# A change to a kernel

A Trainium2 kernel in raw Bass. Each change is traced through the code before it is run; then its result is given, and at the end why.

## The inputs

From the reference program:

~~~python
kernel_name = 'mk_recurrent_d1_jaxref_r8_88a42d'
~~~

The reference program's inputs, by name, type and shape:

~~~text
L0_attn_hidden_states: float32 [8, 512, 256]
L0_attn_Wq: float32 [256, 32, 64]
L0_attn_bq: float32 [32, 64]
L0_attn_Wk: float32 [256, 8, 64]
L0_attn_bk: float32 [8, 64]
L0_attn_Wv: float32 [256, 8, 64]
L0_attn_bv: float32 [8, 64]
L0_attn_Wo: float32 [32, 64, 256]
L0_attn_bo: float32 [256]
L0_attn_sinks: float32 [32]
L0_ffn_weight: float32 [256, 256]
L0_ffn_weight_scale: float32 []
L0_ffn_bias: float32 [256]
~~~

## The kernel

This version passes the check below. Parts that the changes do not touch are left out, as marked.

~~~python
from contextlib import ExitStack
import numpy as np
import concourse.bass as bass
import concourse.mybir as mybir
F32 = mybir.dt.float32
F32R = mybir.dt.float32r
BF16 = mybir.dt.bfloat16
U32 = mybir.dt.uint32
ALU = mybir.AluOpType
ACT = mybir.ActivationFunctionType
AX = mybir.AxisListType
P = 128
BATCH, SEQ, M = 8, 512, 256
HEADS, KV, D = 32, 8, 64
GROUP = HEADS // KV
TILES = SEQ // P
KT = M // P
HALF = D // 2
QUAD = P // HALF
QUADS = KV // QUAD
STEPS = BATCH * KV
NR = 2 * GROUP
DV = D + 1
V_SLOTS = KV + 1
W_K, W_V, W_Q = 0, QUADS * 2 * P, QUADS * 2 * P + KV * D
# ... lines 26 to 28 left out
SCALE = D ** -0.25
# ... lines 30 to 41 left out
FIRST_CHUNKS = KT
Q_IN = 16 * 2
K_IN = 16 * 6
BLOCKS = [[k for k in (t - 1, t + 1, t) if 0 <= k < TILES] for t in range(TILES)]
FIRST = [sum(len(b) for b in BLOCKS[:t]) for t in range(TILES + 1)]
CUT = [sum(len(b) - 1 for b in BLOCKS[:t]) for t in range(TILES + 1)]
NB, NCUT = FIRST[-1], CUT[-1]
def upto(eng, sem, count):
    if count > 0:
        eng.wait_ge(sem, count)
def stand_apart(eng, passed):
    eng.sem_inc(passed, 1)
def back(step, q, n):
    return (step, q - n) if q >= n else (step - 1, q - n + TILES)
def real(step):
    return 0 <= step < STEPS
def window(q):
# ... lines 59 to 77 stand in the diff
                           out):
    x_t = x.rearrange("b (t p) m -> b p t m", p=P)
    out_t = out.rearrange("b (t p) m -> b p t m", p=P)
    with ExitStack() as ctx:
        def sb(name, shape, dt):
            return ctx.enter_context(nc.sbuf_tensor(name, shape, dt))
        w_hi = sb("w_hi", [P, KT, W_ALL], F32R)
        w_lo = sb("w_lo", [P, KT, W_ALL], F32R)
        wo_hi = sb("wo_hi", [P, KV * KT * M], F32R)
        wo_lo = sb("wo_lo", [P, KV * KT * M], F32R)
        ffn_hi = sb("ffn_hi", [P, KT * M], F32R)
        ffn_lo = sb("ffn_lo", [P, KT * M], F32R)
        q_bias = sb("q_bias", [P, 2 * KV], F32)
        k_bias = sb("k_bias", [P, 2 * QUADS], F32)
        v_bias = sb("v_bias", [P, KV * D], F32)
        ffn_bias = sb("ffn_bias", [P, M], F32)
        out_bias = sb("out_bias", [P, M], F32)
# ... lines 95 to 117 left out
        absmax = sb("absmax", [P, BATCH], F32)
# ... lines 119 to 131 left out
        qT_full = sb("qT_full", [P, 2, GROUP, SEQ], F32R)
        qT_high = sb("qT_high", [P, 2, GROUP, SEQ], F32R)
        kT_high = sb("kT_high", [P, 3, SEQ], F32R)
        kT_low = sb("kT_low", [P, 3, SEQ], F32R)
        v = sb("v", [P, V_SLOTS, TILES, DV], F32)
        neg_parts = sb("neg_parts", [P, 2, 2, NR], F32R)
        turned_rows = sb("turned_rows", [NR, 2 * P], F32)
        junk = sb("junk", [P, 2, 3 * P], BF16)
        row_max = sb("row_max", [P, 2, 2, GROUP], F32)
        neg_max = sb("neg_max", [P, 2, GROUP], F32)
        sink_arg = sb("sink_arg", [P, 2, 2, GROUP], F32)
        sink_exp = sb("sink_exp", [P, 2, TILES, GROUP], F32)
        stage = sb("stage", [P, 2 * CHUNK], F32)
        prob = stage[:, 0:NP * GROUP * P].rearrange("p (s n) -> p s n", s=NP)
        den = sb("den", [P, GROUP], F32)
        rden = sb("rden", [P, GROUP], F32)
        o_norm = sb("o_norm", [P, GROUP, D], F32)
# ... lines 149 to 153 left out
        score = [bank(f"score{i}") for i in range(2)]
        pv_bank = bank("pv_bank")
        acc = [bank(f"acc{i}") for i in range(2)]
        pv = pv_bank[:, 0:GROUP * DV].rearrange("p (h d) -> p h d", h=GROUP)
# ... lines 158 to 162 left out
        s_rows_in = sem("rows_in")
        s_ones_ready = sem("ones_ready")
# ... lines 165 to 204 left out
        s_odd_done = sem("odd_done")
        s_rope = sem("rope")
# ... lines 207 to 222 left out
        s_max_rows_done = sem("max_rows_done")
        s_max_pe = sem("max_pe")
        s_max_done = sem("max_done")
        s_small_self = sem("small_self")
        s_mh_done = sem("mh_done")
# ... lines 228 to 263 left out
        def _(sp):
            def load_x(m):
                if m >= 3:
                    sp.wait_ge(s_ln_done, m - 1)
                buf, got, _ = first_x(m)
                sp.dma_start(buf[:, :, :], x_t[m]).then_inc(got, 16)
            def load_chunk(n):
                if n >= 2:
                    sp.wait_ge(s_w_lo_done, n - 1)
                sp.dma_start(staged(n), chunks[n][0]).then_inc(stage_in[n % 2], 16)
            def keys_in(t):
                quad, r = t // QUAD, slice(t % QUAD, P, QUAD)
                sp.wait_ge(s_k_lo, 2 * quad + 2)
                upto(sp, s_score_pe, NB * (t - 2))
                upto(sp, s_kT_in, K_IN * t)
                for row, part in ((0, k_first_hi), (HALF, k_second_hi), (D, k_first_hi), (D + HALF, k_second_hi)):
                    sp.dma_start(kT_high[row:row + HALF, t % 3, :].bitcast(F32), part[r, :]).then_inc(s_kT_in, 16)
                for row, part in ((0, k_first), (HALF, k_second)):
                    sp.dma_start(kT_low[row:row + HALF, t % 3, :].bitcast(F32), part[r, :]).then_inc(s_kT_in, 16)
            def queries_in(a):
                parts = ((0, q_first, q_first_hi, s_first_lo, s_qT_first_in),
                         (HALF, q_second, q_second_hi, s_second_lo, s_qT_second_in))
                upto(sp, s_score_pe, NB * (a - 1))
                for row, low, high, ready, done in parts:
                    sp.wait_ge(ready, a + 1)
                    upto(sp, done, Q_IN * a)
                    sp.dma_start(qT_full[row:row + HALF, a % 2, :, :].bitcast(F32), low[:, :]).then_inc(done, 16)
                    sp.dma_start(qT_full[D + row:D + row + HALF, a % 2, :, :].bitcast(F32), high[:, :]) \
                        .then_inc(done, 16)
            def highs_in(b):
                sp.wait_ge(s_qT_first_in, Q_IN * (b + 1))
                sp.wait_ge(s_qT_second_in, Q_IN * (b + 1))
# ... lines 296 to 308 stand in the diff
            def step(it):
                n, k = it // KV, it % KV
# ... lines 311 to 328 stand in the diff
                    sp.wait_ge(s_xq_done, 2)
                    sp.dma_start(x_in[:, :, :], x_t[1]).then_inc(s_x_got, 16)
                if k == 2 and 0 <= n < BATCH:
                    if n == 0:
                        sp.wait_ge(s_ln_done, BATCH)
                    else:
                        sp.wait_ge(s_out_put, 32 * n)
                    sp.dma_start(x_res[:, :, :], x_t[n]).then_inc(s_res_got, 16)
                if k == KV - 1 and 0 <= n < BATCH - 2:
                    sp.wait_ge(s_xq_done, 2 * n + 4)
                    sp.dma_start(x_in[:, :, :], x_t[n + 2]).then_inc(s_x_got, 16)
            load_x(0)
            load_chunk(0)
            load_chunk(1)
            for dst, src in consts:
                sp.dma_start(dst, src).then_inc(s_const_in, 16)
            load_x(1)
# ... lines 346 to 348 left out
            for m in range(3, BATCH):
# ... lines 350 to 356 left out
            sp.wait_ge(s_out_put, 32 * BATCH)
        @block.gpsimd
        def _(pool):
# ... lines 360 to 364 left out
            nc.gpsimd.memset(ones[:, :], 1.0).then_inc(s_ones_ready, 1)
# ... lines 366 to 377 left out
            def turn_even(a):
                pool.wait_ge(s_even_done, a + 1)
                upto(pool, s_qT_first_in, Q_IN * a)
                upto(pool, s_qT_second_in, Q_IN * a)
                nc.gpsimd.tensor_tensor(q_first[:, :], q_even[:, :], cos[:, :], ALU.mult).then_inc(s_rope, 1)
                nc.gpsimd.tensor_tensor(q_second[:, :], q_even[:, :], sin[:, :], ALU.mult).then_inc(s_rope, 1)
            def turn_odd(a):
                pool.wait_ge(s_odd_done, a + 1)
# ... lines 386 to 401 left out
            def keys_sum(quad):
                pool.wait_ge(s_k_turned, 4 * quad + 4)
# ... lines 404 to 407 left out
            def keys_low(quad):
                pool.wait_ge(s_k_hi, 2 * quad + 2)
                nc.gpsimd.tensor_tensor(k_first[:, :], k_first[:, :], k_first_hi[:, :], ALU.subtract) \
                    .then_inc(s_k_lo, 1)
                nc.gpsimd.tensor_tensor(k_second[:, :], k_second[:, :], k_second_hi[:, :], ALU.subtract) \
                    .then_inc(s_k_lo, 1)
# ... lines 414 to 418 left out
            def cut(c, q):
                for n, k in enumerate(BLOCKS[q]):
                    if k == q:
                        continue
                    pool.wait_ge(s_exp_done, NB * c + FIRST[q] + n + 1)
                    sign = 1 if k > q else -1
                    pr = prob[:, q % 2 * 3 + n, :].rearrange("p (h n) -> p h n", h=GROUP)
                    stand_apart(pool, s_pool_passed)
                    nc.gpsimd.affine_select(out=pr, in_=pr, compare_op=ALU.is_ge, fill=0.0, base=0,
                                            pattern=[[0, GROUP], [sign, P]], channel_multiplier=-sign) \
                        .then_inc(s_cut_done, 1)
            def step(it):
                n, k = it // KV, it % KV
                a = it + 2
                quad = 2 * n + 1 + k // 4
                new_keys = k in (2, 6) and quad < BATCH * QUADS
                for q in range(TILES):
                    if it < 0 and (it + 2) * TILES + q + 2 < BATCH:
                        rstd_of((it + 2) * TILES + q + 2)
                    if (k, q) == (1, 2) and 0 <= n < BATCH - 1:
# ... lines 439 to 444 stand in the diff
                        turn_even(a)
                    if q == 1 and real(a):
# ... lines 447 to 455 stand in the diff
            rstd_of(0)
            rstd_of(1)
            for it in range(-2, STEPS + 1):
                step(it)
        @block.scalar
        def _(act):
            def chunk_high(n):
                act.wait_ge(stage_in[n % 2], 16 * (n // 2 + 1))
                if n == FFN_CHUNK:
                    act.wait_ge(s_const_in, 16 * len(consts))
                    nc.scalar.activation(staged(n), staged(n), ACT.Copy, scale=scale_w[:, 0:1]).then_inc(s_w_scaled, 1)
                    act.wait_ge(s_w_scaled, 1)
                nc.scalar.activation(chunks[n][1], staged(n), ACT.Copy).then_inc(s_w_hi_done, 1)
            act.wait_ge(s_id_ready, 3)
            nc.scalar.activation(ident_b[:, :], ident[:, :], ACT.Copy).then_inc(s_id_ready, 1)
            nc.scalar.activation(ident_r[:, :], ident[:, :], ACT.Copy).then_inc(s_id_ready, 1)
# ... lines 472 to 477 left out
            def scale_x(m):
                act.wait_ge(s_inv_ready, 1)
                act.wait_ge(s_xn_done, m + BATCH if m else 1)
# ... lines 481 to 487 left out
            def exps(c, q, n):
                act.wait_ge(s_score_pe, NB * c + FIRST[q] + n + 1)
                nc.scalar.activation(prob[:, q % 2 * 3 + n, :], score[(FIRST[q] + n) % 2][:, :], ACT.Exp) \
                    .then_inc(s_exp_done, 1)
            def even_out(a):
                act.wait_ge(s_q_pe, 2 * a + 1)
                upto(act, s_rope, 6 * (a - 1) + 2)
                nc.scalar.activation(q_even[:, :], ring[1][:, :], ACT.Identity,
                                     bias=q_bias[:, a % KV * 2:a % KV * 2 + 1]).then_inc(s_even_done, 1)
            def odd_out(a):
                act.wait_ge(s_q_pe, 2 * a + 2)
                upto(act, s_rope, 6 * a)
                nc.scalar.activation(q_odd[:, :], ring[1][:, :], ACT.Identity,
                                     bias=q_bias[:, a % KV * 2 + 1:a % KV * 2 + 2]).then_inc(s_odd_done, 1)
            def first_high(a):
                act.wait_ge(s_rope, 6 * a + 4)
                nc.scalar.activation(q_first_hi[:, :].bitcast(F32R), q_first[:, :], ACT.Copy).then_inc(s_first_hi, 1)
            def second_high(a):
                act.wait_ge(s_rope, 6 * a + 6)
                nc.scalar.activation(q_second_hi[:, :].bitcast(F32R), q_second[:, :], ACT.Copy) \
                    .then_inc(s_second_hi, 1)
            def keys_high(quad):
                act.wait_ge(s_k_summed, 2 * quad + 2)
                nc.scalar.activation(k_first_hi[:, :].bitcast(F32R), k_first[:, :], ACT.Copy).then_inc(s_k_hi, 1)
# ... lines 512 to 522 stand in the diff
            def step(it):
                n, k = it // KV, it % KV
                a, b = it + 2, it + 1
                quad = 2 * n + 1 + k // 4
                for q in range(TILES):
                    fill = (it + 2) * TILES + q
                    other = chunk_at(n, k, q)
                    if it == 0 and q == 0:
                        scale_x(0)
                        act.wait_ge(s_w_lo_done, N_CHUNKS)
                    if q == 0 and real(a):
                        even_out(a)
                    if real(it):
                        exps(it, q, 0)
                        exps(it, q, 1)
                    if q == 0 and real(a):
                        odd_out(a)
                    if other is not None and other[0] == "x":
                        x_high(other[1], 0)
                        x_high(other[1], 1)
                    if other is not None and other[0] == "xq":
                        xq_turned(n, 0)
# ... lines 545 to 560 stand in the diff
                    if (k, q) in ((2, 0), (4, 0)) and 0 <= n < BATCH:
                        ffn_exp(n, k // 2 - 1)
                    if (k, q) == (6, 0) and 1 <= n + 1 < BATCH:
                        scale_x(n + 1)
            chunk_high(0)
            chunk_high(1)
            for k in range(KT):
                x_high(0, k)
            for it in range(-2, STEPS + 1):
                step(it)
        @block.vector
        def _(dve):
            def statistics(buf, tiles):
                for t in tiles:
                    nc.vector.bn_stats(stats[:, t, :], buf[:, t, :]).then_inc(s_ln_bn, 1)
            def moments_of(i):
                upto(dve, s_xn_done, i)
# ... lines 578 to 608 left out
            def quantise(m, j):
# ... lines 610 to 613 left out
                upto(dve, s_xqT_pe, KT * m)
# ... lines 615 to 619 left out
            def ffn_bias_on(n, j):
                upto(dve, s_fin_done, (n - 1) * 2 + j + 1)
# ... lines 622 to 626 left out
            def ffn_clamp(n, j):
                dve.wait_ge(s_ffn_z, n * 2 + 2)
                dve.wait_ge(s_xq_done, n * 2 + 2)
                upto(dve, s_gate_done, n * 2 + j)
# ... lines 631 to 640 left out
            def ffn_gate(n, j):
                dve.wait_ge(s_ffn_inverse, n * 8 + j * 4 + 4)
                pair = gate[:, 2 * j:2 * j + 2, :]
                nc.vector.tensor_tensor(pair, pair, ffn_e[:, :, :], ALU.mult).then_inc(s_gate_done, 1)
            def gated(n, j):
# ... lines 646 to 648 left out
                pair = gate[:, 2 * j:2 * j + 2, :]
# ... lines 650 to 654 left out
                nc.vector.tensor_tensor(pair, sums, pair, ALU.mult).then_inc(s_gated, 1)
            def keys_turn(quad, odd):
                dve.wait_ge(s_k_pe, 2 * quad + odd + 1)
                b = k_bias[:, quad % QUADS * 2 + odd:quad % QUADS * 2 + odd + 1]
                if odd:
                    parts = ((k_first_hi, sin), (k_second_hi, cos))
                else:
                    upto(dve, s_kT_in, K_IN * QUAD * quad)
                    parts = ((k_first, cos), (k_second, sin))
                for dst, turn in parts:
                    nc.vector.scalar_tensor_tensor(dst[:, :], ring[1][:, :], b, turn[:, :], ALU.add, ALU.mult) \
                        .then_inc(s_k_turned, 1)
            def values(m, t):
                dve.wait_ge(s_v_pe, TILES * m + t + 1)
                last = KV - 1 + m % 2
                nc.vector.tensor_tensor(v[:, 0:KV - 1, t, 0:D],
                                        ring[1][:, 0:(KV - 1) * D].rearrange("p (g d) -> p g d", d=D),
                                        v_bias[:, 0:(KV - 1) * D].rearrange("p (g d) -> p g d", d=D), ALU.add)
                nc.vector.tensor_tensor(v[:, last, t, 0:D], ring[1][:, (KV - 1) * D:], v_bias[:, (KV - 1) * D:],
                                        ALU.add).then_inc(s_v_done, 1)
            def maximum(b, q, h):
                dve.wait_ge(s_max_pe, TILES * GROUP * b + GROUP * q + heads_of(q).index(h) + 1)
                if q % 2 == 0 and h == 0:
                    upto(dve, s_neg_done, 2 * b + q // 2 - 2 + 1)
                k0, cols = window(q)
                m0 = (k0 - q + 1) * P
                stand_apart(dve, s_dve_passed)
                nc.vector.tensor_tensor_reduce(junk[:, h % 2, 0:cols], ring[h % 2][:, 0:cols], mask[:, m0:m0 + cols],
                                               1.0, LOWEST, ALU.add, ALU.max,
                                               row_max[:, q // 2, q % 2, h:h + 1]).then_inc(s_max_done, 1)
            def negated(s, pair):
                g, i = s % KV, 2 * s + pair
                dve.wait_ge(s_max_done, TILES * GROUP * s + 2 * GROUP * (pair + 1))
                upto(dve, s_sink_done, i - 1)
                n_s = neg_sink[:, g * GROUP:(g + 1) * GROUP].rearrange("p (a h) -> p a h", a=1) \
                    .broadcast_to([P, 2, GROUP])
# ... lines 691 to 701 stand in the diff
                dve.wait_ge(s_sink_done, 2 * c + q // 2 + 1)
                dve.wait_ge(s_pv_pe, i + 1)
                nc.vector.tensor_tensor(den[:, :], pv[:, :, D], sink_exp[:, c % 2, q, :], ALU.add) \
                    .then_inc(s_norm_self, 1)
                dve.wait_ge(s_norm_self, 2 * i + 1)
                nc.vector.reciprocal(rden[:, :], den[:, :]).then_inc(s_norm_self, 1)
                dve.wait_ge(s_norm_self, 2 * i + 2)
                upto(dve, s_oT_pe, i)
                nc.vector.tensor_tensor(o_norm[:, :, :], pv[:, :, 0:D],
                                        rden[:, :].rearrange("p (h a) -> p h a", a=1).broadcast_to([P, GROUP, D]),
                                        ALU.mult).then_inc(s_norm_done, 1)
            def o_low(c, q):
                dve.wait_ge(s_oT_hi_done, TILES * c + q + 1)
                nc.vector.tensor_tensor(oT_lo[:, q % 2, :], ring[2][:, 0:KT * P], oT_hi[:, q % 2, :].bitcast(F32),
                                        ALU.subtract).then_inc(s_oT_lo_done, 1)
            def largest():
                dve.wait_ge(s_ln_done, BATCH)
# ... lines 719 to 728 left out
            def beside(it, n, k, q):
                m = n + 1
                fill = (it + 2) * TILES + q
                if it < 0:
                    if fill + 2 < BATCH:
                        buf, got, count = first_x(fill + 2)
                        dve.wait_ge(got, count)
                        statistics(buf, range(TILES))
                        moments_of(fill + 2)
                    if 3 <= fill + 2 <= BATCH:
                        measure(fill + 1)
                    if fill == BATCH - 1:
                        largest()
                    return
                if (k, q) in ((0, 0), (0, 1)) and n == 0:
                    exponents(0, q)
                    quantise(0, q)
                if (k, q) in ((0, 1), (0, 3)) and n >= 1:
                    gated(n - 1, q // 2)
                if (k, q) in ((1, 0), (1, 1)) and m < BATCH:
                    if q == 0:
                        dve.wait_ge(s_x_got, 16 * (m + 1))
                    statistics(x_in, (2 * q, 2 * q + 1))
                    if q == 1:
# ... lines 753 to 759 stand in the diff
                    if slot == 0:
                        ffn_clamp(n, j)
                    elif slot == 2:
                        ffn_one_more(n, j)
                    elif 3 <= slot <= 6:
                        ffn_invert(n, j, slot - 3)
                    elif slot == 7:
                        ffn_gate(n, j)
                if k >= 6 and m < BATCH:
                    if (k, q) in ((6, 2), (7, 0)):
                        exponents(m, k - 6)
                    elif (k, q) in ((6, 3), (7, 1)):
                        quantise(m, k - 6)
            def step(it):
                n, k = it // KV, it % KV
                b = it + 1
# ... lines 776 to 787 stand in the diff
                        elif other[0] == "v":
                            values(other[1], other[2])
                        elif other[0] == "x":
# ... lines 791 to 801 stand in the diff
                        normalise(fill + 2, first_x(fill + 2)[0], range(TILES))
# ... lines 803 to 809 stand in the diff
            normalise(0, x_in, range(TILES))
            measure(0)
            chunk_low(0)
            x_low(0, 0)
            x_low(0, 1)
            chunk_low(1)
            dve.wait_ge(s_const_in, 16 * len(consts))
            nc.vector.tensor_scalar(neg_sink[:, :], neg_sink[:, :], -1.0, None, ALU.mult).then_inc(s_sink_negated, 1)
            dve.wait_ge(s_x_odd_got, 16)
            statistics(gate, range(TILES))
            moments_of(1)
            keys_turn(0, 0)
            keys_turn(0, 1)
            normalise(1, gate, range(TILES))
            measure(1)
            dve.wait_ge(s_sink_negated, 1)
# ... lines 826 to 828 left out
        def _(pe):
# ... lines 830 to 847 left out
                                                    stop=(k == KT - 1 and part is ffn_lo))
                last.then_inc(s_ffn_pe, 1)
            def project(col, done):
                products = [(w, xs, k) for k in range(KT)
                            for w, xs in ((w_hi, xT_hi), (w_lo, xT_hi), (w_hi, xT_lo))]
                for n, (w, xs, k) in enumerate(products):
                    last = nc.tensor.matmul(ring[1][:, :], w[:, k, col:col + P], xs[:, k, :], start=(n == 0),
                                            stop=(n == len(products) - 1))
                last.then_inc(done, 1)
            def project_values(t):
                products = [(xs, w, k) for k in range(KT)
                            for xs, w in ((xT_hi, w_hi), (xT_hi, w_lo), (xT_lo, w_hi))]
                for n, (xs, w, k) in enumerate(products):
                    last = nc.tensor.matmul(ring[1][:, :], xs[:, k, t * P:(t + 1) * P], w[:, k, W_V:W_V + KV * D],
                                            start=(n == 0), stop=(n == len(products) - 1))
                last.then_inc(s_v_pe, 1)
            def queries(a, odd):
# ... lines 865 to 871 stand in the diff
                        pe.wait_ge(s_odd_done, 1)
                    if a == 2:
                        pe.wait_ge(s_w_lo_done, N_CHUNKS)
                project(W_Q + (a % KV * 2 + odd) * P, s_q_pe)
            def turn_max(s, pair):
                pe.wait_ge(s_neg_done, 2 * s + pair + 1)
                upto(pe, s_max_rows_done, 2 * s + pair)
                for t in range(2):
# ... lines 880 to 899 stand in the diff
                nc.tensor.matmul(ring[h % 2][:, 0:cols], qT_full[:, b % 2, h, q * P:(q + 1) * P],
                                 kT_high[:, b % 3, k0 * P:k0 * P + cols], start=True, stop=True).then_inc(s_max_pe, 1)
            def ring1_read(other):
                kind, i, j = other
                if kind == "k":
                    pe.wait_ge(s_k_turned, 4 * i + 2 * j + 2)
                elif kind == "v":
                    pe.wait_ge(s_v_done, TILES * i + j + 1)
                elif kind == "x":
                    pe.wait_ge(s_xT_lo_done, KT * i + KT)
                else:
                    pe.wait_ge(s_xqT_done, KT * i + KT)
            def scores(c, q, n):
                k, blk = BLOCKS[q][n], FIRST[q] + n
# ... lines 914 to 925 stand in the diff
                    if c % KV == 0:
                        pe.wait_ge(s_v_done, TILES * (c // KV) + min(q + 2, TILES))
                    pe.wait_ge(s_exp_done, NB * c + FIRST[q + 1])
                    pe.wait_ge(s_cut_done, NCUT * c + CUT[q + 1])
                    upto(pe, s_norm_done, TILES * c + q)
                slot = c % KV if c % KV < KV - 1 else KV - 1 + c // KV % 2
                for n, k in enumerate(BLOCKS[q]):
                    last = nc.tensor.matmul(pv[:, h, :], prob[:, q % 2 * 3 + n, h * P:(h + 1) * P],
                                            v[:, slot, k, :], start=(n == 0), stop=(n == len(BLOCKS[q]) - 1))
                if h == GROUP - 1:
                    last.then_inc(s_pv_pe, 1)
            def turn_o(c, q):
                pe.wait_ge(s_norm_done, TILES * c + q + 1)
                upto(pe, s_oT_lo_done, TILES * c + q)
                o_flat = o_norm[:, :, :].rearrange("p h d -> p (h d)")
                for k in range(KT):
# ... lines 942 to 944 left out
            def out_project(c, q):
                fresh = c % KV == 0 and q % 2 == 0
                if fresh:
                    upto(pe, s_fin_read, (c // KV - 1) * 2 + q // 2 + 1)
# ... lines 949 to 951 left out
                        col = (c % KV * KT + k) * M
                        last = nc.tensor.matmul(acc[q // 2][:, (q % 2) * M:(q % 2 + 1) * M],
                                                left[:, q % 2, k * P:(k + 1) * P], right[:, col:col + M],
                                                start=fresh and k == 0 and left is oT_hi and right is wo_hi, stop=True,
                                                skip_group_check=True)
                last.then_inc(s_wo_pe, 1)
            def largest():
                pe.wait_ge(s_amax_done, 1)
                pe.wait_ge(s_max_rows_done, 1)
                nc.tensor.transpose(ring[2][0:1, 0:P], amax[:, :], ident[:, :]).then_inc(s_amax_pe, 1)
                pe.wait_ge(s_amax_self, 3)
                nc.tensor.matmul(ring[2][:, 0:1], ones[:, :], scale_row[:, 2:3], start=True, stop=True) \
                    .then_inc(s_scale_pe, 1)
            def other_chunk(other, b, q):
                kind, i, j = other
                upto(pe, s_max_done, TILES * GROUP * b + GROUP * q)
                if kind == "k":
                    project(W_K + (i % QUADS * 2 + j) * P, s_k_pe)
                elif kind == "v":
                    if i == 0 and j > 0:
                        pe.wait_ge(s_v_done, j)
                    project_values(j)
                elif kind == "x":
                    turn_x(i, 1)
                else:
                    turn_xq(i, 1)
            def step(it):
                n, k = it // KV, it % KV
                b = it + 1
# ... lines 981 to 1015 stand in the diff
                        queries(it + 2, 0)
                    if real(it):
                        scores(it, q, 0)
                        scores(it, q, 1)
                    if q == 0 and real(it + 2):
                        queries(it + 2, 1)
                    def extra():
                        if other is not None:
                            if other[0] == "x":
                                pe.wait_ge(s_xn_done, other[1] + BATCH)
                                ring2_free()
                                turn_x(other[1], 0)
                            if other[0] == "xq":
# ... lines 1029 to 1041 stand in the diff
                        weighed(2)
                        row(2)
                    else:
                        row(0)
                        extra()
                        weighed(0)
                        if real(it) and len(BLOCKS[q]) > 2:
                            scores(it, q, 2)
                        maxima_turn()
                        if it == -1 and q == 3:
                            largest()
                        row(2)
                        weighed(1)
                        row(1)
                        weighed(2)
                    heads_turn()
                    weighed(3)
                    row(3)
# ... lines 1060 to 1066 stand in the diff
            pe.wait_ge(s_xT_lo_done, KT)
            pe.wait_ge(s_w_lo_done, FIRST_CHUNKS)
            project(W_K, s_k_pe)
            pe.wait_ge(s_k_turned, 2)
            project(W_K + P, s_k_pe)
            for it in range(-2, STEPS + 1):
                step(it)
def kernel(L0_attn_hidden_states, L0_attn_Wq, L0_attn_bq, L0_attn_Wk, L0_attn_bk, L0_attn_Wv, L0_attn_bv, L0_attn_Wo,
           L0_attn_bo, L0_attn_sinks, L0_ffn_weight, L0_ffn_weight_scale, L0_ffn_bias):
    import concourse.bacc as bacc
    from concourse.bass_utils import run_bass_kernel_spmd
    def host(a):
        return np.asarray(a)
    wq = host(L0_attn_Wq).reshape(KT, P, KV, GROUP, HALF, 2).transpose(0, 1, 2, 5, 4, 3).reshape(KT, P, KV * 2 * P)
    wk = host(L0_attn_Wk).reshape(KT, P, QUADS, QUAD, HALF, 2).transpose(0, 1, 2, 5, 4, 3) \
        .reshape(KT, P, QUADS * 2 * P)
    wv = host(L0_attn_Wv).reshape(KT, P, KV * D)
    w_all = np.concatenate([wk, wv, wq], axis=2)
    b_q = host(L0_attn_bq).reshape(KV, GROUP, HALF, 2).transpose(2, 1, 0, 3).reshape(P, KV * 2)
    b_k = host(L0_attn_bk).reshape(QUADS, QUAD, HALF, 2).transpose(2, 1, 0, 3).reshape(P, QUADS * 2)
    w_o = host(L0_attn_Wo).reshape(KV * KT, P, M).transpose(1, 0, 2).reshape(P, KV * KT * M)
    w_ffn = host(L0_ffn_weight).T.reshape(KT, P, M).transpose(1, 0, 2).reshape(P, KT * M)
    inv_freq = np.float32(1.0) / np.float32(WAVELENGTH) ** (np.arange(D // 2, dtype=np.float32) * np.float32(2.0) / D)
    freqs = np.arange(SEQ, dtype=np.float32)[:, None] * inv_freq.astype(np.float32)[None, :]
    cos = np.repeat((np.cos(freqs) * np.float32(SCALE)).T, QUAD, axis=0)
    sin = np.repeat((np.sin(freqs) * np.float32(SCALE)).T, QUAD, axis=0)
    arrays = {"x": host(L0_attn_hidden_states), "w_all": w_all, "b_q": b_q, "b_k": b_k,
              "b_v": host(L0_attn_bv).reshape(KV * D), "w_o": w_o, "b_o": host(L0_attn_bo),
# ... lines 1095 to 1100 left out
    out = nc.dram_tensor("out", (BATCH, SEQ, M), F32, kind="ExternalOutput").ap()
# ... lines 1102 to 1104 left out
~~~

## The check

Each version is built for the chip and then run in the instruction-level simulator with its race detector on. The run must end, and the outputs must be finite and agree with the reference within bounds. A version can fail by a data race, a semaphore race, a deadlock, NaN or inf, wrong values, a read of memory that it has not written, or a refusal by the build. The simulator fills memory that was never written with NaN and refuses most reads of bytes that still belong to an earlier tile.

## Change 1, to the kernel above

~~~diff
--- before.py
+++ after.py
@@ -59,19 +59,19 @@
     k0 = max(q - 1, 0)
     return k0, (min(q + 1, TILES - 1) - k0 + 1) * P
 def heads_of(q):
-    return (0, 1, 2, 3) if q == 0 else (0, 2, 1, 3)
+    return (0, 1, 2, 3) if q == TILES - 1 else (0, 2, 1, 3)
 def chunk_at(n, k, q):
     if (k, q) in ((1, 2), (1, 3)):
         return ("k", 2 * n + 1, q - 2) if 0 <= n < BATCH else None
-    if (k, q) in ((5, 2), (5, 3)):
-        return ("k", 2 * n + 2, q - 2) if n + 1 < BATCH else None
+    if (k, q) in ((5, 3), (6, 1)):
+        return ("k", 2 * n + 2, k - 5) if 0 <= n and n + 1 < BATCH else None
     if k == KV - 1 and q >= 1:
         return ("v", n + 1, q - 1) if n + 1 < BATCH else None
     if (k, q) == (0, 1):
         return ("v", n, TILES - 1) if 0 <= n < BATCH else None
-    if (k, q) == (0, 3):
+    if (k, q) == (0, 2):
         return ("xq", n, 1) if 0 <= n < BATCH else None
-    if (k, q) == (5, 1):
+    if (k, q) == (5, 2):
         return ("x", n + 1, 1) if n + 1 < BATCH else None
     return None
 def gated_window_attention(nc, x, w_all, b_q, b_k, b_v, w_o, b_o, sinks, w_ffn, w_scale, b_ffn, rope_cos, rope_sin,
@@ -296,13 +296,6 @@
                 upto(sp, s_qT_high_in, 16 * b)
                 sp.dma_start(qT_high[0:D, b % 2, :, :].bitcast(F32), qT_full[D:2 * D, b % 2, :, :].bitcast(F32)) \
                     .then_inc(s_qT_high_in, 16)
-            def rows_in(s, pair):
-                sp.wait_ge(s_max_rows_done, 2 * s + pair + 1)
-                if s == 0 and pair == 0:
-                    sp.wait_ge(s_ones_ready, 3)
-                for h in range(GROUP):
-                    sp.dma_start(qT_high[D + 2 * h:D + 2 * h + 2, s % 2, h, pair * 2 * P:(pair + 1) * 2 * P]
-                                 .bitcast(F32), turned_rows[2 * h:2 * h + 2, :]).then_inc(s_rows_in, 16)
             def result(n, j):
                 sp.wait_ge(s_fin_done, n * 2 + j + 1)
                 sp.dma_start(out_t[n][:, 2 * j:2 * j + 2, :], x_res[:, 2 * j:2 * j + 2, :]).then_inc(s_out_put, 16)
@@ -311,18 +304,12 @@
                 t, a, b = it + 2, it + 2, it + 1
                 if real(b):
                     highs_in(b)
-                if real(it):
-                    rows_in(it, 1)
-                if real(t) and t % QUAD:
+                if real(t):
                     keys_in(t)
                 if k == 0 and n >= 1:
                     result(n - 1, 0)
-                if real(it + 1):
-                    rows_in(it + 1, 0)
                 if real(a):
                     queries_in(a)
-                if real(t) and t % QUAD == 0:
-                    keys_in(t)
                 if k == 0 and n >= 1:
                     result(n - 1, 1)
                 if it == 0:
@@ -439,6 +426,8 @@
                         rstd_of(n + BATCH)
                     if q == 1 and real(a):
                         turn_odd(a)
+                    if q == 3 and k == 6 and new_keys:
+                        keys_low(quad)
                     if real(it):
                         cut(it, q)
                     if q == 0 and real(a):
@@ -447,9 +436,9 @@
                         turn_rest(a)
                         first_low(a)
                         second_low(a)
-                    if q == 2 and new_keys:
+                    if (k, q) in ((2, 0), (6, 2)) and new_keys:
                         keys_sum(quad)
-                    if q == 3 and new_keys:
+                    if (k, q) == (2, 2) and new_keys:
                         keys_low(quad)
                     if k == 0 and n >= 1 and q in (1, 3):
                         finish(n - 1, q // 2)
@@ -512,11 +501,14 @@
                 nc.scalar.activation(k_second_hi[:, :].bitcast(F32R), k_second[:, :], ACT.Copy).then_inc(s_k_hi, 1)
             def max_rows(s, pair):
                 act.wait_ge(s_max_turned_pe, 2 * s + pair + 1)
-                upto(act, s_rows_in, 16 * GROUP * (2 * s + pair))
+                upto(act, s_rows_in, 16 * (2 * s + pair))
                 nc.scalar.activation(turned_rows[:, :].bitcast(F32R), ring[2][0:NR, 0:2 * P], ACT.Copy) \
                     .then_inc(s_max_rows_done, 1)
                 nc.scalar.activation(sink_exp[:, s % 2, 2 * pair:2 * pair + 2, :], sink_arg[:, pair, :, :], ACT.Exp) \
                     .then_inc(s_sink_done, 1)
+                act.wait_ge(s_max_rows_done, 2 * s + pair + 1)
+                nc.scalar.dma_start(qT_high[D:D + 2, s % 2, :, pair * 2 * P:(pair + 1) * 2 * P].bitcast(F32),
+                                    turned_rows[:, :]).then_inc(s_rows_in, 16)
             def o_high(c, q):
                 act.wait_ge(s_oT_pe, TILES * c + q + 1)
                 nc.scalar.activation(oT_hi[:, q % 2, :], ring[2][:, 0:KT * P], ACT.Copy).then_inc(s_oT_hi_done, 1)
@@ -545,16 +537,16 @@
                         xq_turned(n, 1)
                     if real(it) and len(BLOCKS[q]) > 2:
                         exps(it, q, 2)
-                    if q == 0 and real(it):
+                    if q == 1 and real(it):
                         max_rows(it, 1)
-                    if q == 2 and real(b):
+                    if q == 3 and real(b):
                         max_rows(b, 0)
                     if real(back(it, q, 2)[0]):
                         o_high(*back(it, q, 2))
                     if q == 1 and real(a):
                         first_high(a)
                         second_high(a)
-                    if q == 3 and k in (2, 6) and quad < BATCH * QUADS:
+                    if (k, q) in ((2, 1), (6, 2)) and quad < BATCH * QUADS:
                         keys_high(quad)
                     if it < 0 and fill + FIRST_CHUNKS < N_CHUNKS:
                         chunk_high(fill + FIRST_CHUNKS)
@@ -691,11 +683,11 @@
                 nc.vector.scalar_tensor_tensor(neg_max[:, :, :], row_max[:, pair, :, :], -1.0, n_s, ALU.mult, ALU.min) \
                     .then_inc(s_small_self, 1)
                 dve.wait_ge(s_small_self, i + 1)
-                parts = neg_parts[:, pair, :, :].rearrange("p t (h w) -> p t h w", w=2)
-                nc.vector.tensor_copy(parts[:, :, :, 0], neg_max[:, :, :]).then_inc(s_mh_done, 1)
+                parts = neg_parts[:, pair, :, :].rearrange("p t (w h) -> p t w h", w=2)
+                nc.vector.tensor_copy(parts[:, :, 0, :], neg_max[:, :, :]).then_inc(s_mh_done, 1)
                 nc.vector.tensor_tensor(sink_arg[:, pair, :, :], neg_max[:, :, :], n_s, ALU.subtract)
                 dve.wait_ge(s_mh_done, i + 1)
-                nc.vector.tensor_tensor(parts[:, :, :, 1], neg_max[:, :, :], parts[:, :, :, 0].bitcast(F32),
+                nc.vector.tensor_tensor(parts[:, :, 1, :], neg_max[:, :, :], parts[:, :, 0, :].bitcast(F32),
                                         ALU.subtract).then_inc(s_neg_done, 1)
             def normalised(c, q):
                 i = TILES * c + q
@@ -753,7 +745,7 @@
                         moments_of(n + BATCH)
                 if (k, q) in ((2, 1), (4, 1)) and m < BATCH:
                     normalise(n + BATCH, x_in, (k - 2, k - 1))
-                if (k, q) in ((1, 1), (1, 3)) and n < BATCH:
+                if (k, q) in ((1, 0), (1, 2)) and n < BATCH:
                     ffn_bias_on(n, q // 2)
                 if 2 <= k <= 5 and n < BATCH:
                     j, slot = k // 2 - 1, k % 2 * TILES + q
@@ -776,12 +768,13 @@
                 for q in range(TILES):
                     fill = (it + 2) * TILES + q
                     other = chunk_at(n, k, q)
-                    if q == 0 and real(it):
+                    r, tile = back(it + 1, q, 1)
+                    if q == 1 and real(it):
                         negated(it, 1)
-                    if q == 2 and real(b):
+                    if q == 3 and real(b):
                         negated(b, 0)
-                    if real(b):
-                        maximum(b, q, 0)
+                    if real(r):
+                        maximum(r, tile, 0)
                     if other is not None:
                         if other[0] == "k":
                             keys_turn(other[1], other[2])
@@ -791,11 +784,11 @@
                             x_low(other[1], 0)
                             x_low(other[1], 1)
                     beside(it, n, k, q)
-                    for h in heads_of(q)[1:]:
+                    for h in heads_of(tile)[1:]:
                         if h == GROUP - 1 and real(back(it, q, 2)[0]):
                             o_low(*back(it, q, 2))
-                        if real(b):
-                            maximum(b, q, h)
+                        if real(r):
+                            maximum(r, tile, h)
                     if real(back(it, q, 1)[0]):
                         normalised(*back(it, q, 1))
                     if it < 0 and fill + 2 < BATCH:
@@ -803,7 +796,6 @@
                     if it < 0 and fill + FIRST_CHUNKS < N_CHUNKS:
                         chunk_low(fill + FIRST_CHUNKS)
             nc.vector.memset(kT_low[D:D + 32, :, :].bitcast(F32), 1.0).then_inc(s_ones_ready, 1)
-            nc.vector.memset(qT_high[D:D + HALF, :, :, :].bitcast(F32), 0.0).then_inc(s_ones_ready, 1)
             dve.wait_ge(s_x_got, 16)
             statistics(x_in, range(TILES))
             moments_of(0)
@@ -865,7 +857,7 @@
                 if odd:
                     pe.wait_ge(s_even_done, a + 1)
                 else:
-                    upto(pe, s_max_done, TILES * GROUP * (a - 1) if a > 1 else 0)
+                    upto(pe, s_max_done, TILES * GROUP * (a - 1) - GROUP)
                     if a == KV * 0:
                         pe.wait_ge(s_k_turned, 4)
                     if a == 1:
@@ -880,20 +872,20 @@
                     last = nc.tensor.matmul(ring[2][0:NR, t * P:(t + 1) * P], neg_parts[:, pair, t, :], ident_r[:, :],
                                             start=True, stop=True)
                 last.then_inc(s_max_turned_pe, 1)
-            def score_rows(b, q, h, it):
+            def score_rows(b, q, h, it, slot):
                 if q == 0 and h == 0:
                     pe.wait_ge(s_qT_first_in, Q_IN * (b + 1))
                     pe.wait_ge(s_qT_second_in, Q_IN * (b + 1))
                     pe.wait_ge(s_kT_in, K_IN * (b + 1))
                 if h == 1:
-                    other = chunk_at(it // KV, it % KV, q)
-                    if q == 0 and real(it + 2):
+                    other = chunk_at(it // KV, it % KV, slot)
+                    if slot == 0 and real(it + 2):
                         pe.wait_ge(s_odd_done, it + 3)
                     elif other is not None:
                         ring1_read(other)
                 done = TILES * GROUP * b + GROUP * q
                 if h < 2:
-                    upto(pe, s_max_done, done - (0 if h == 1 else 1 if q == 1 else 2))
+                    upto(pe, s_max_done, done - (0 if h == 1 else 1 if q == 0 else 2))
                 else:
                     pe.wait_ge(s_max_done, done + heads_of(q).index(h - 2) + 1)
                 k0, cols = window(q)
@@ -914,12 +906,12 @@
                 if n == 0 and q == 0:
                     pe.wait_ge(s_qT_high_in, 16 * (c + 1))
                 if n == 0 and q % 2 == 0:
-                    pe.wait_ge(s_rows_in, 16 * GROUP * (2 * c + q // 2 + 1))
+                    pe.wait_ge(s_rows_in, 16 * (2 * c + q // 2 + 1))
                 upto(pe, s_exp_done, NB * c + blk - 1)
                 nc.tensor.matmul(score[blk % 2][:, :], kT_high[:, c % 3, k * P:(k + 1) * P],
                                  qT_full[:, c % 2, :, q * P:(q + 1) * P], start=True, stop=False)
-                nc.tensor.matmul(score[blk % 2][:, :], kT_low[0:D + NR, c % 3, k * P:(k + 1) * P],
-                                 qT_high[0:D + NR, c % 2, :, q * P:(q + 1) * P], start=False, stop=True) \
+                nc.tensor.matmul(score[blk % 2][:, :], kT_low[0:D + 2, c % 3, k * P:(k + 1) * P],
+                                 qT_high[0:D + 2, c % 2, :, q * P:(q + 1) * P], start=False, stop=True) \
                     .then_inc(s_score_pe, 1)
             def weigh(c, q, h):
                 if h == 0:
@@ -981,35 +973,38 @@
                 for q in range(TILES):
                     other = chunk_at(n, k, q)
                     c1, c2, c3 = back(it, q, 1), back(it, q, 2), back(it, q, 3)
+                    r, tile = back(it + 1, q, 1)
                     def ring2_free():
                         if real(c3[0]):
                             pe.wait_ge(s_oT_lo_done, TILES * c3[0] + c3[1] + 1)
+                        elif it == 0 and q == 2:
+                            pe.wait_ge(s_max_rows_done, 2)
                     def row(h):
-                        if real(b):
-                            score_rows(b, q, h, it)
+                        if real(r):
+                            score_rows(r, tile, h, it, q)
                     def weighed(h):
                         if real(c1[0]):
                             weigh(*c1, h)
                     def maxima_turn():
-                        if q == 0 and real(it):
+                        if q == 1 and real(it):
                             ring2_free()
                             if it == 0:
                                 pe.wait_ge(s_inv_ready, 1)
                             turn_max(it, 1)
-                        if q == 2 and real(b):
+                        if q == 3 and real(b):
                             ring2_free()
                             turn_max(b, 0)
                     def heads_turn():
                         if real(c2[0]):
-                            if q == 0 and real(it):
+                            if q == 1 and real(it):
                                 pe.wait_ge(s_max_rows_done, 2 * it + 2)
-                            if q == 2 and real(b):
+                            if q == 3 and real(b):
                                 pe.wait_ge(s_max_rows_done, 2 * b + 1)
                             if other is not None and other[0] == "x":
                                 pe.wait_ge(s_xT_lo_done, KT * other[1] + 1)
                             if other is not None and other[0] == "xq":
                                 pe.wait_ge(s_xqT_done, KT * n + 1)
-                            if (k, q) in ((1, 1), (1, 3)) and n < BATCH:
+                            if (k, q) in ((1, 0), (1, 2)) and n < BATCH:
                                 pe.wait_ge(s_ffn_z, 2 * n + q // 2 + 1)
                             turn_o(*c2)
                     if q == 0 and real(it + 2):
@@ -1029,13 +1024,13 @@
                                 pe.wait_ge(s_xq_done, 2 * n + 2)
                                 ring2_free()
                                 turn_xq(n, 0)
-                            other_chunk(other, b, q)
-                        if (k, q) in ((1, 1), (1, 3)) and 0 <= n < BATCH:
+                            other_chunk(other, r, tile)
+                        if (k, q) in ((1, 0), (1, 2)) and 0 <= n < BATCH:
                             ring2_free()
                             ffn(n, q // 2)
                     if q == 0:
                         weighed(0)
-                        maxima_turn()
+                        extra()
                         row(0)
                         weighed(1)
                         row(1)
@@ -1060,7 +1055,7 @@
                     if real(c3[0]):
                         out_project(*c3)
             pe.wait_ge(s_id_ready, 5)
-            pe.wait_ge(s_ones_ready, 3)
+            pe.wait_ge(s_ones_ready, 2)
             pe.wait_ge(s_xn_done, 1)
             turn_x(0, 0)
             turn_x(0, 1)
~~~

### Trace

1. Hunks in order, without judgement.
- `heads_of`: order (0,1,2,3) moves from tile 0 to tile 3. `chunk_at`: quad 2n+2 keys go to (5,3),(6,1), xq to (0,2), x to (5,2), and a guard `0 <= n` is added.
- SP: `rows_in` removed (waits `s_max_rows_done`, `s_ones_ready` 3). `keys_in` always precedes `queries_in`.
- Pool: `keys_sum` at (2,0),(6,2); `keys_low` at (2,2),(6,3).
- ACT: `max_rows` issues one DMA into `qT_high[D:D+2]`, `s_rows_in` +16. `max_rows` moves to slots 1 and 3; `keys_high` to (2,1),(6,2).
- DVE: `neg_parts` is laid out (w h). FFN bias at (1,0),(1,2). Negation at slots 1 and 3. Maxima are one slot later, through `r, tile`. The `qT_high` memset goes.
- PE: the `queries` threshold, `score_rows` with `slot`, contraction over D+2 rows, the row thresholds, `ring2_free` at (it 0, q 2), maxima turns at slots 1 and 3, `extra()` in slot 0, `other_chunk(other, r, tile)`, `s_ones_ready` 2.

2. Layout of the rows. `neg_parts` now has column w*4+h, so `turned_rows` row w*4+h holds part w of head h. The destination `[2, 4, 256]` is walked w, h, column, and the source `[8, 256]` in the same order. The passing `queries_in` already copies `[128, ...]` into `[32, 4, 512]` this way. Rows 64 and 65 meet ones in `kT_low[D:D+32]`, so hi + lo of the negated maximum is added. Rows 66 to 71 of `qT_high` are no longer read (`0:D + 2`), so losing the memset leaves no unwritten read.

3. `s_ones_ready`: the Pool `ones` memset and the DVE `kT_low` memset give 2, the new threshold.

4. Is the ACT DMA ordered? It follows `act.wait_ge(s_max_rows_done, 2*s+pair+1)`. The next write of `turned_rows` waits `16 * (2*s+pair)`, so just one such DMA is in flight. The `qT_high[.., s % 2]` rows were last read by scores of s-2. ACT has already waited on `s_score_pe` values of step s-1 (pair 0) or s (pair 1). Reader counts: scores(c,0) wait 16*(2c+1), scores(c,2) wait 16*(2c+2). These match.

5. Maxima schedule. Slot q≥1 of `it` holds tile q-1 of it+1, and slot 0 holds tile 3 of it. Negating (b,0) at slot 3 needs tiles 0 and 1, done in slots 1 and 2. Negating (it,1) at slot 1 needs tiles 2 and 3, done in slots 3 and 0. `row_max` half 0 is rewritten at tile 0 after `s_neg_done` 2b-1, half 1 at tile 2 after 2b; both were traced earlier on DVE.

6. Ring thresholds. PE slot 0 issues heads 0,1,2,3 and this is tile 3, so `heads_of` agrees. For tile 0, `ring[0]` was last read by head 2 of tile 3, the third maximum: done-1. For the other tiles the predecessor order is 0,2,1,3, so head 2 is second: done-2. `queries(a, 0)` follows tile 2 of step a-2: 16*(a-2)+12 = 16*(a-1)-4, as written.

7. Keys. Quad 1 is turned at (1,2),(1,3), summed at (2,0), high at (2,1), low at (2,2); SP `keys_in(4)` in it 2 then passes `s_k_lo` 4. Quad 2 is turned at (5,3),(6,1), summed and high at (6,2), low at (6,3), and `keys_in(8)` runs in it 6. PE needs it in it 7, so no cycle shows.

8. `ring[1]` at start-up. Besides the maxima it serves queries, keys, values and transposes. The guard after the odd queries is inside `score_rows`: `if slot == 0 and real(it + 2): pe.wait_ge(s_odd_done, it + 3)`, reached only from `row(1)`, and `row` now needs `real(r)`.
- it=-2: slot 0 has r=-2, no rows. `queries(0, 1)` is covered by the explicit `s_odd_done` 1 at a == 1.
- it=-1, slot 0: `back(0, 0, 1)` gives (-1, 3), not real, so no row at all. `queries(1, 0)` and `queries(1, 1)` still run, since `real(it + 2)` is real(1). The second writes `ring[1]` and brings `s_q_pe` to 4. ACT `odd_out(1)` then reads `ring[1][:, :]` and raises `s_odd_done` to 2.
- Before the change b=0 was real here, so slot 0's `row(1)` waited `s_odd_done` 2. That wait is gone with the row.

9. What does PE do next? Slot 0: no weighing, `extra()` is empty for (k,q)=(7,0), no turn. Slot 1: `row(0)` is (r=0, tile=0) and waits `s_qT_first_in` 32, `s_qT_second_in` 32 and `s_kT_in` 96; its `upto` on -1 is void. Then `extra()`: `chunk_at(-1, 7, 1)` is ("v", 0, 0). `other_chunk` waits `upto(s_max_done, 0)`, void, and the wait for v applies only when `j > 0`. `project_values(0)` then writes `ring[1]` with start.

10. Could the slot 1 waits imply that `odd_out(1)` finished? `s_qT_*_in` 32 comes from `queries_in(0)`, gated by `s_first_lo` 1 and `s_second_lo` 1. Those stem from ACT's `first_high(0)` and `second_high(0)` in it=-2, slot 1. `s_kT_in` 96 comes from `keys_in(0)`, gated by `s_k_lo` 2. All of these precede `odd_out(1)` in ACT's order (it=-1, slot 0), and none follows it. `s_even_done` 2, waited by `queries(1, 1)`, also comes before it. So nothing orders the ACT read of `ring[1]` before the value matmuls. The Trainium skill's PSUM page says a TensorE write beside a ScalarE access of one bank and quadrant is a collision that the hardware does not arbitrate. All 128 partitions are in play on both sides.

11. Later trips. At it=0, slot 0, r=(0,3) is real and `row(1)` waits `s_odd_done` 3. In it=-1, slots 2 and 3, `row(1)` of the preceding slot has waited `ring1_read`. From it=62 on there are no queries. The gap is at it=-1 only.

12. `ring[2]`: the it=0, slot 2 case is closed by `s_max_rows_done` 2, and `largest()` by `s_max_rows_done` 1. `sink_exp` is rewritten after `s_neg_done`, which DVE raises after the normalisation of step s-2.

13. Weighing: the row layout, single DMA, thresholds and key chain hold. The missing `s_odd_done` 2 between `odd_out(1)` and `project_values(0)` leaves a read and a write of `ring[1]` unordered on every schedule, early in the run. Should the actual times overlap, q_odd of step 1 would also be damaged, but the race is met first. The forecast is a data race on that PSUM bank.

Verdict before the run: it fails with a data race (chance of passing: 5 in 100).

### Result

The version failed with a data race.

~~~text
PsumBankConflict: PSUM bank conflict (core 0): PE WRITE(ring1) and the earlier Activation READ(ring1) both use PSUM bank 1, partitions 0-31, and nothing orders them: the earlier instruction is Activation instruction #19 and engine PE is only synchronized with Activation instructions through #18.
Prior Instruction I-3988 : ACT Activation wait:S[rope]>=6 out=[dt.float32@q_odd_set:[[512, 128], [1, 512]]] in=[dt.float32@ring1_set:[[512, 128], [1, 512]], dt.float32@q_bias_set+3:[[16, 128], [1, 1]], 1, 0] func=ActivationFunctionType.Identity  update:S[odd_done]++1
Current Instruction I-15302 :  PE Matmult out=[dt.float32@ring1_set:[[512, 128], [1, 512]]] in=[dt.float32r@w_hi_set+512:[[6144, 128], [1, 512]], dt.float32r@xT_hi_set:[[1024, 128], [1, 128]]] start_tensor_calc=True stop_tensor_calc=False tile_size=(128, 128) tile_position=(0, 0) 
~~~

## Trying a fix

Steps 8 to 10 found this. Activation #19 is `odd_out(1)`, which waits `rope` for 6 and raises `odd_done`; PE, synchronized through #18, starts `project_values(0)` into `ring1`. PE must wait for `s_odd_done` 2 there, since no slot 0 row stands before this one write.

~~~diff
--- before.py
+++ after.py
@@ -961,4 +961,6 @@
                     project(W_K + (i % QUADS * 2 + j) * P, s_k_pe)
                 elif kind == "v":
+                    if (i, j) == (0, 0):
+                        pe.wait_ge(s_odd_done, 2)
                     if i == 0 and j > 0:
                         pe.wait_ge(s_v_done, j)
~~~

The wait orders the first value matmul after the read by `odd_out(1)`. It cannot close a cycle: that activation needs `s_q_pe` 4, raised by PE in slot 0, and `s_rope` 6, from the turns of step 0. The third `s_odd_done` increment follows later query matmuls, so it cannot race the wait. Later odd reads are waited by `row(1)` of slot 0. The main risk is a hidden second fault in the shifted key or `ring[2]` schedule, whose left-out lines cannot be recounted. Chance of passing: 84 in 100.

The patched version passed the check.

The run confirms that one wait for `s_odd_done` 2 before `project_values(0)` removes the reported conflict and that no second fault shows; the patched version was not run on a chip. It cures the fault and keeps the whole change. It gives up only the overlap of `odd_out(1)` with the first value matmuls, which the bank forbids. The printed code shows no other write of `ring1` that the change left without its wait for `s_odd_done`. The key and `ring[2]` hunks passed only together, so none is proven alone.

## Why change 1 failed

The rule that decides the case is that a TensorE write and a ScalarE read of one PSUM bank and quadrant must be ordered. It comes from the check's message, and the Trainium skill's PSUM page agrees. Before the change `row` tested `real(b)` with b=0, so the wait inside `score_rows` still ran in slot 0. A chip would be harmed if the accesses overlap in time, by error 1004 and mostly wrong data in the read. It would be harmed too if the value matmuls wrote `ring1` before the read: `q_odd` of step 1 would then be made from their sums.

The trace in hindsight. The forecast before the first run was right. Steps 8 to 10 decided it and hold: `back(0, 0, 1)` = (-1, 3), the lost wait of value 2, and the finding that the waits of slot 1 (32, 32, 96) all precede `odd_out(1)` in ACT's order. The limit to it=-1 in step 11 agrees with a repair that adds one wait only for `(i, j) == (0, 0)`. The patched version differs from the failing one only by that wait, so its pass in the simulator supports the closures of steps 2 to 7 and 12 there. It settles nothing about the chip.

To carry over. When work is moved behind a different guard such as `real(r)`, list every wait that lives inside it. For each trip in which the new guard is false where the old one was true, check that the accesses which those waits ordered are still ordered by something else.
